# A change to a kernel

A Trainium2 kernel in raw Bass. Each change is traced through the code before it is run; then its result is given, and at the end why.

## The inputs

From the reference program:

~~~python
kernel_name = 'mk_seq_preln_d1_jaxref_r4_938cf9'
~~~

The reference program's inputs, by name, type and shape:

~~~text
L0_attn_hidden_states: float32 [8, 512, 512]
L0_attn_wq_a: float32 [384, 512]
L0_attn_q_norm_w: float32 [384]
L0_attn_wq_b: float32 [3072, 384]
L0_attn_wkv_a: float32 [192, 512]
L0_attn_kv_norm_w: float32 [128]
L0_attn_wkv_b: float32 [4096, 128]
L0_attn_wo: float32 [512, 2048]
L0_ffn_gate_w: float32 [512, 1536]
L0_ffn_up_w: float32 [512, 1536]
L0_ffn_down_w: float32 [1536, 512]
L0_ffn_gate_scale: float32 [1536]
L0_ffn_up_scale: float32 [1536]
L0_ffn_down_scale: float32 [512]
~~~

## The kernel

This version passes the check below. Parts that the changes do not touch are left out, as marked.

~~~python
from contextlib import ExitStack
import concourse.bass as bass
import numpy as np
from concourse import mybir
F32 = mybir.dt.float32
F16 = mybir.dt.float16
F8 = mybir.dt.float8e4
I32 = mybir.dt.int32
U16 = mybir.dt.uint16
ALU = mybir.AluOpType
ACT = mybir.ActivationFunctionType
AX_X = mybir.AxisListType.X
P = 128
B, S, H = 8, 512, 512
NH = 16
QL, KL = 384, 128
DN, DR, DV = 128, 64, 128
DQK = DN + DR
FF = 1536
NT = S // P
NK = H // P
NQ = QL // P
NF = FF // P
# ... lines 24 to 26 left out
XS = 2.0**6
WS = 2.0**8
QS = 2.0**6
# ... lines 30 to 37 left out
PROJ = 1.0 / (XS * WS)
# ... lines 39 to 53 left out
N_CT = NH + 1
B_PLAIN = 2
N_DUO = NH // 2 - 1
HB = H // 2
N_BLK = 7
W_B11, W_B21, W_T1, W_T2, W_T3, W_T4, W_B22 = range(N_BLK)
N_EARLY = 4
X_E1, X_O1, X_O2, X_S3, X_S1, X_S2, X_S4 = range(N_BLK)
# ... lines 62 to 65 left out
N_ROT = 2 * NT
N_ROT_FFN = 5
NS = 2.0**13
# ... lines 69 to 71 left out
def build(nc, x, w_a, w_pe, w_nope, w_k, w_v, w_o, norm_cols, kv_norm_row, w_ffn,
          gate_scale, up_scale, down_scale, ident_d, cos_d, sin_d, out):
    ctx = ExitStack()
    with ctx:
# ... lines 76 to 103 left out
        esum = sb("esum", [P, 2, NT], F32)
# ... lines 105 to 127 left out
        P32 = carve(o_pbuf, F32, NT, S)
# ... lines 129 to 138 left out
        CT = carve(o_misc + 4608, F16, 2, S)
# ... lines 140 to 142 left out
        KRAW = carve(o_q, F32, NT, KL + DR)
# ... lines 144 to 156 left out
        QPE = carve(o_qpe, F16, NH, NT, 2 * DR)
        QN = carve(o_qpe + 9728, F32, NT, QL)
# ... lines 159 to 172 left out
        XT1 = carve(o_xn, F16, 2, NT, NK, P)
        STG = carve(o_xt, F16, 2, NT, H)
# ... lines 175 to 179 left out
        X32 = duo[:, 2 * n_blk:4 * n_blk].bitcast(F32).rearrange("p (m n) -> p m n", m=N_BLK)
        XP = [duo[:, (4 + 2 * q) * n_blk:(6 + 2 * q) * n_blk].rearrange("p (a m n) -> p a m n", a=2, m=N_BLK)
              for q in range(2)]
        assert 8 * n_blk == 2 * N_DUO * 2 * H
        T32 = carve(o_misc, F32, 4, HB)
        XE = carve(o_misc, F32, 2, HB)
        dsum_duo = sb("dsum_duo", [P, 2, NT], F32)
        rden_duo = sb("rden_duo", [P, 2, NT], F32)
# ... lines 188 to 205 left out
        bank = [ctx.enter_context(nc.psum_tensor(f"bank{i}", [P, 512], F32)) for i in range(4, 8)]
        SC = ctx.enter_context(nc.psum_tensor("scores", [P, 4, 512], F32))
        BQ, BC, BO, BT = bank
        OBANK = (BO, BT, BC, BO)
        OBANK_END = (BO, BT, BC, BQ)
        VBANK_END = ((BQ[:, :], BC[:, :]), (SC[:, 0], SC[:, 1]))
# ... lines 212 to 217 left out
        DBANK = (BO, BT, BC)
        def order_of_duo(b, j):
# ... lines 220 to 225 stand in the diff
            return SC[:, n, :] if n < 4 else bank[n - 4][:, :]
# ... lines 227 to 257 left out
        def tile(t):
            return slice(t * P, (t + 1) * P)
        def mul3(pe, dst, ls, rs, first, last):
            pe.matmul(dst, lhsT=ls(0), rhs=rs(0), start=first, stop=False)
            pe.matmul(dst, lhsT=ls(0), rhs=rs(1), start=False, stop=False)
            return pe.matmul(dst, lhsT=ls(1), rhs=rs(0), start=False, stop=last)
# ... lines 264 to 274 left out
        def rot_buf(a, n):
# ... lines 276 to 282 stand in the diff
        SETUP_N = N_W + N_VO_SETUP
# ... lines 284 to 292 left out
        def _(sp):
# ... lines 294 to 318 left out
                sp.sem_inc(s["turn"])
# ... lines 320 to 323 left out
                sp.sem_inc(s["turn"])
# ... lines 325 to 329 left out
                sp.sem_inc(s["turn"])
# ... lines 331 to 349 left out
                    sp.sem_inc(s["turn"])
# ... lines 351 to 357 left out
            def next_input(b):
                sp.wait_ge(s["qkv"], (b + 1) * 2 * NT)
                if isinstance(b, int) and b == 0:
                    sp.wait_ge(s["qpel"], N_ROT)
                    sp.wait_ge(s["ab_lo"], N_AB - N_AB_FIRST)
                for half in range(2):
                    two = slice(2 * half, 2 * half + 2)
                    sp.dma_start(XN[:, two], xb[bass.ds(b + 1, 1), :, two].rearrange("a p t d -> (a p) t d")).then_inc(
                        s["ld_x"], 16)
            def turn_input(b, p, stg):
                sp.wait_ge(s["xs"], (b + 1) * 2 * NT)
                for half in range(2):
                    two = slice(2 * half, 2 * half + 2)
# ... lines 371 to 376 stand in the diff
                    sp.wait_ge(s[made], a * NT + 2 * half + 2)
                    sp.sem_inc(s["turn"])
                    sp.dma_start_transpose(QT[:, p, two].rearrange("p t k q -> p (t k) q"),
                                           query_halves(a)[:, p, two, :].rearrange("p t n -> p (t n)")).then_inc(qt_t[half], 16)
# ... lines 381 to 383 left out
                sp.sem_inc(s["turn"])
# ... lines 385 to 388 left out
                sp.sem_inc(s["turn"])
# ... lines 390 to 399 left out
            def early_blocks(b, j):
# ... lines 401 to 403 left out
                else:
                    sp.wait_ge(s["outp"], order_of_duo(b, j - 1) + N_EARLY)
                sp.dma_start(WB[:, :, 0:N_EARLY], w_duo[j, :, :, 0:N_EARLY]).then_inc(s["w_early"], 16)
            def late_blocks(b, j):
# ... lines 408 to 414 stand in the diff
                    if i == 6:
                        sp.wait_ge(s["qpel"], (b + 1) * N_ROT)
                    if i == 1:
                        sp.wait_ge(s["rot"], (b + 1) * 2 * N_ROT)
# ... lines 419 to 431 left out
                            sums_of_blocks(i // 2 - 2)
# ... lines 433 to 442 stand in the diff
                    sums_of_blocks(N_DUO - 1)
                sp.wait_ge(s["ctp"], (b + 1) * N_CT)
                sp.dma_start(DSC, down_scale.rearrange("(a d) -> a d", a=1).broadcast_to((P, H))).then_inc(s["ld_dsc"], 16)
# ... lines 446 to 448 left out
                        weight_chunk(c)
# ... lines 450 to 455 stand in the diff
                        weight_chunk(NC_HEADS + 4)
# ... lines 457 to 490 left out
            output_matrix(2)
# ... lines 492 to 499 stand in the diff
            def absorbed_weights(m):
# ... lines 501 to 606 left out
            def scores(b, pair, par):
# ... lines 608 to 621 left out
                for t in range(NT):
                    dst = SC[:, t, :]
                    pe.matmul(dst, lhsT=Q1[:, par, tile(t)], rhs=KA[:, :], start=False, stop=False)
                    mul3(pe, dst, lambda p: QA[:, par, p, tile(t)], lambda p: KT[:, p, :], False, True).then_inc(s["sp"], 1)
            def values(b, pair, par, dst=BC):
                g, n = b * NH + pair * 2 + par, b * N_CT + pair * 2 + par
# ... lines 628 to 633 stand in the diff
                        pe.wait_ge(s["outr"], b * (NH * NT))
                elif not (isinstance(g, int) and g == 0 or dst is BQ):
                    pe.wait_ge(s["outr"], g * NT)
# ... lines 637 to 644 left out
            def values_by_halves(b, par, dsts, ready=(), halves=range(2)):
                for half in halves:
                    pe.wait_ge(p_t[par][half], (b + 1) * (NH // 2) * 32)
                    if half < len(ready):
                        pe.wait_ge(*ready[half])
                    cols, two = slice(2 * half * P, 2 * half * P + 2 * P), slice(2 * half, 2 * half + 2)
                    for j in range(NT):
                        for m, (p, q) in enumerate(((0, 0), (1, 0), (0, 1))):
                            r = pe.matmul(dsts[half][:, cols], lhsT=KV[:, p, j, :], rhs=PT[:, par, q, two, j, :],
                                          start=(j == 0 and m == 0), stop=(j == NT - 1 and m == 2))
                    r.then_inc(s["ctp"], 1)
# ... lines 656 to 662 stand in the diff
                before = order_of_head(b, h)
# ... lines 664 to 674 left out
            def end_of_attention(b):
                final = NH // 2 - 1
                scores(b, final, 0)
                values(b, final - 1, 0)
# ... lines 679 to 688 stand in the diff
                duo_late(b, N_DUO - 1)
                last = ((s["ph"], ph + 1), (s["ph"], ph + 2))
# ... lines 691 to 693 left out
            def project_out(b, pair, par):
# ... lines 695 to 699 left out
                final = isinstance(h, int) and h == NH - 1
                n = b * N_CT + h + 1
                for t in range(NT):
                    if t == 0:
                        pe.wait_ge(s["cth"], n)
                        pe.wait_ge(s["ctl"], n)
# ... lines 706 to 716 stand in the diff
                    for m, (p, q) in enumerate(((0, 0), (0, 1), (1, 0))):
# ... lines 718 to 736 stand in the diff
            def duo_late(b, j):
                n, base = (b - B_PLAIN) * N_DUO + j + 1, order_of_duo(b, j)
                pe.wait_ge(s["w_late"], 16 * n)
                pe.wait_ge(s["outr"], base + 4)
# ... lines 741 to 746 stand in the diff
                if i >= 2:
# ... lines 748 to 756 stand in the diff
                return (pair, 0) if par else (pair - 1, 1)
            def head_step(b, pair, par, first=False, ahead=True, weights=False):
# ... lines 759 to 769 left out
            def attention(b, last, first):
                base = b * NH
# ... lines 772 to 798 left out
                final = NH // 2 - 1
# ... lines 800 to 810 left out
                pe.wait_ge(s["xt1"], (b + 1) * 64)
# ... lines 812 to 828 stand in the diff
                pe.wait_ge(s["ph"], ph + 2)
# ... lines 830 to 843 left out
            def ffn(b, last, first):
# ... lines 845 to 873 left out
                def down(c):
# ... lines 875 to 877 left out
                    for t in range(NT):
                        for p in range(2):
                            m = pe.matmul(SC[:, t, :], lhsT=FU[:, c % 4, p, tile(t)], rhs=WD[:, c, :],
                                          start=(c == 0 and p == 0), stop=(c == NF - 1 and p == 1))
                        if c == NF - 1:
# ... lines 883 to 895 stand in the diff
                        if c == NF - 1 or t == 2:
                            m.then_inc(s["dn"], 1)
# ... lines 898 to 921 left out
                for c in range(1, NF):
                    if c == 1 and not last:
# ... lines 924 to 936 stand in the diff
                down(NF - 2)
                absorb(1, (b + 1) * NH + 1)
                down(NF - 1)
            def batch(b, last, first=False):
                attention(b, last, first)
                ffn(b, last, first)
# ... lines 943 to 953 left out
        def _(act):
            def absorbed_hi(m):
                act.wait_ge(s["ab_psum"], m + 1)
                _, _, src, dst, scale = ab_step(m)
                act.activation(dst(0), by_head(src), ACT.Copy, scale=scale).then_inc(s["w_hi"], 1)
            def absorbed_copy(m):
# ... lines 960 to 962 left out
                _, _, src, _, scale = ab_step(m)
# ... lines 964 to 1024 left out
            def rot_hi(a, n):
                half, t = n // NT, n % NT
                act.wait_ge(s["rot"], a * 2 * N_ROT + 2 * n + 2)
                act.activation(QPE[:, half * 8:half * 8 + 8, t, DR * (t % 2):DR * (t % 2) + DR],
                               rot_buf(a, n).rearrange("p (h d) -> p h d", h=NH // 2), ACT.Copy).then_inc(s["qpeh"], 1)
            def setup_queries_and_keys():
# ... lines 1031 to 1054 left out
                    absorbed_both(m)
                rot_hi(0, 4)
# ... lines 1057 to 1064 stand in the diff
                    if landed is not None and t % 2 == 0:
                        act.wait_ge(p_t[par][t // 2], landed)
                    act.activation(P32[:, t, :], SC[:, t, :], ACT.Exp, scale=EXP_SCALE, bias=shift[:, t:t + 1],
                                   accum_out=esum[:, par, t:t + 1]).then_inc(s["ex"], 1)
                    act.activation(PH[:, par, t, :], SC[:, t, :], ACT.Exp, scale=EXP_SCALE,
                                   bias=shift[:, t:t + 1]).then_inc(s["ph"], 1)
            def probs_divided(b, i):
                g, par, n = b * NH + i, i % 2, (b - B_PLAIN) * (2 * N_DUO) + i
                for t in range(NT):
# ... lines 1074 to 1076 left out
                    act.activation(P32[:, t, :], SC[:, t, :], ACT.Exp, scale=EXP_SCALE, bias=shift[:, t:t + 1],
                                   accum_out=esum[:, par, t:t + 1]).then_inc(s["ex"], 1)
                for t in range(NT):
                    if t % 2 == 0:
                        act.wait_ge(s["rdn"], 2 * n + 1 + t // 2)
# ... lines 1082 to 1096 stand in the diff
                if weights:
# ... lines 1098 to 1103 left out
            def sum_hi(j):
                act.wait_ge(s["t_sum"], 10 * (j + 1))
                act.wait_ge(s["outp"], (NH + 2 * j + 2) * NT)
                act.wait_ge(s["t_plain"], 16 * 3 * (j + 1))
                act.activation(WVO[:, 2 * j].rearrange("p a n -> p (a n)"), T32.rearrange("p m n -> p (m n)"),
                               ACT.Copy).then_inc(s["t_hi"], 1)
            def context_hi(b, i):
                j = i // 2
# ... lines 1112 to 1123 stand in the diff
                if not first:
# ... lines 1125 to 1149 left out
                elif plain:
                    for i in range(2, NH - 2):
# ... lines 1152 to 1154 left out
                        if 7 <= i < 7 + NT:
                            next_rows_hi(b, i - 7)
                else:
# ... lines 1158 to 1174 stand in the diff
                        round_rest(chunk_of(i))
# ... lines 1176 to 1228 left out
            def batch(b, last, first=False, plain=False):
                attention(b, last, first, plain)
                ffn(b, last, first)
# ... lines 1232 to 1261 left out
        def _(dve):
            def split_lo(dst, src, scale, hi):
                return dve.scalar_tensor_tensor(out=dst, in0=src, scalar=scale, in1=hi, op0=ALU.mult, op1=ALU.subtract)
# ... lines 1265 to 1352 left out
            def next_rows(b, t):
                if t == 0:
                    dve.wait_ge(s["ln1_chain"], (b + 1) * LN1_N)
                dve.tensor_scalar(XN[:, t, :], XN[:, t, :], mv[:, t, 0:1], rs_x[:, t:t + 1], ALU.subtract,
                                  ALU.mult).then_inc(s["x32"], 1)
# ... lines 1358 to 1393 left out
            def rot_lo(a, n):
                half, t = n // NT, n % NT
                heads = slice(half * 8, half * 8 + 8)
                dve.wait_ge(s["qpeh"], a * N_ROT + n + 1)
                hi, lo = (slice(DR * o, DR * o + DR) for o in (t % 2, 1 - t % 2))
                dve.tensor_tensor(QPE[:, heads, t, lo], rot_buf(a, n).rearrange("p (h d) -> p h d", h=NH // 2),
                                  QPE[:, heads, t, hi], ALU.subtract).then_inc(s["qpel"], 1)
# ... lines 1401 to 1450 left out
            def context(n, cols, src=BC):
                dve.wait_ge(s["ctp"], n + 1)
                dve.tensor_scalar(CT[:, 0, cols], src[:, cols], CS, None, ALU.mult).then_inc(s["cth"], 1)
                dve.wait_ge(s["cth"], n + 1)
                split_lo(CT[:, 1, cols], src[:, cols], CS, CT[:, 0, cols]).then_inc(s["ctl"], 1)
            def add_out(g, t, banks=OBANK, by=rden):
                done = g * NT if g < B_PLAIN * NH else order_of_head(g // NH, g % NH)
                if t == 0:
                    dve.wait_ge(s["rden"], sums_done(g))
                    if g >= B_PLAIN * NH:
                        dve.wait_ge(s["outr"], done)
                dve.wait_ge(s["outp"], done + t + 1)
                dve.scalar_tensor_tensor(out=XR[:, t, :], in0=banks[t][:, :], scalar=by[:, t:t + 1],
                                         in1=XR[:, t, :], op0=ALU.mult, op1=ALU.add).then_inc(s["outr"], 1)
            def reciprocals(b, i):
                g, par = b * NH + i, i % 2
# ... lines 1467 to 1474 stand in the diff
                dve.wait_ge(s["ctp"], n + 1)
                k = (b - B_PLAIN) * N_DUO + j
# ... lines 1477 to 1481 left out
                dve.tensor_scalar(x, BC[:, :].rearrange("p (m n) -> p m n", m=2), 1.0 / NS, None,
                                  ALU.mult).then_inc(s["cth"], 1)
            def context_lo(b, i):
                j, par = i // 2, i % 2
# ... lines 1486 to 1495 stand in the diff
                    dve.wait_ge(s["ld_res"], b * 16 + 16)
                dve.wait_ge(s["outp"], base + k + 1)
# ... lines 1498 to 1503 left out
                dve.scalar_tensor_tensor(out=to, in0=DBANK[bk][:, :].rearrange("p (t n) -> p t n", t=2),
                                         scalar=1.0 / (KS * VS), in1=to, op0=ALU.mult, op1=ALU.add).then_inc(s["outr"], 1)
# ... lines 1506 to 1512 stand in the diff
                if i >= 2:
# ... lines 1514 to 1530 stand in the diff
                    round_chunk(chunk)
# ... lines 1532 to 1551 left out
            def attention(b, last, first):
                base = b * NH
# ... lines 1554 to 1568 left out
                elif b < B_PLAIN:
                    head_step(1, b, 1)
                    for n in range(N_ROT_FFN + 1, N_ROT):
                        rot_lo(b, n)
                else:
# ... lines 1574 to 1588 stand in the diff
                    if not first and 7 <= i < 7 + NT:
                        next_rows(b, i - 7)
            def end_of_attention(b):
                g, u, n = b * NH + NH - 1, b + 1, b * N_CT + NH - 1
                cols = [slice(2 * half * P, 2 * half * P + 2 * P) for half in range(2)]
# ... lines 1594 to 1599 left out
                def norm(half):
                    two = (2 * half, 2 * half + 1)
# ... lines 1602 to 1611 left out
                duo_adds(b, N_DUO - 2, (0,))
                context_lo(b, NH - 4)
# ... lines 1614 to 1624 stand in the diff
                duo_adds(b, N_DUO - 1, (0, 1, 2, 3, 4, 5))
# ... lines 1626 to 1641 left out
            def last_of_attention(b, first):
# ... lines 1643 to 1658 left out
                    output_lo(NH - 1)
# ... lines 1660 to 1666 stand in the diff
                        add_out(g - 2, t)
                if first:
                    clip_chunk(chunk_of(NH - 2))
# ... lines 1670 to 1677 stand in the diff
                half_context = lambda half: context(n + half, slice(2 * half * P, 2 * half * P + 2 * P),
# ... lines 1679 to 1702 left out
            def ffn(b, last, first):
# ... lines 1704 to 1714 left out
                for c in range(NF):
# ... lines 1716 to 1727 left out
                        continue
# ... lines 1729 to 1734 stand in the diff
                    if c == 5:
# ... lines 1736 to 1743 left out
                for t in range(NT):
# ... lines 1745 to 1752 stand in the diff
                    qa_lo((b + 1) * NH + 1, 1)
            def batch(b, last, first=False):
                attention(b, last, first)
                if last:
                    end_of_attention(b)
                else:
                    last_of_attention(b, first)
                ffn(b, last, first)
# ... lines 1761 to 1780 left out
        def _(pool):
# ... lines 1782 to 1787 left out
                pool.tensor_tensor(rq[:, :, 0], by_cos[:, :, 0], by_sin[:, :, 1], ALU.subtract).then_inc(s["rot"], 1)
                pool.tensor_tensor(rq[:, :, 1], by_sin[:, :, 0], by_cos[:, :, 1], ALU.add).then_inc(s["rot"], 1)
# ... lines 1790 to 1828 left out
                    pool.sem_inc(s["turn"])
# ... lines 1830 to 1832 left out
                pool.sem_inc(s["turn"])
                pool.tensor_copy(stg[:, 0, t, :], XN[:, t, :]).then_inc(s["xs"], 1)
                pool.wait_ge(s["xs"], n + 1)
                pool.tensor_tensor(stg[:, 1, t, :], XN[:, t, :], stg[:, 0, t, :], ALU.subtract).then_inc(s["xs"], 1)
            def next_rows_lo(b, t):
                pool.wait_ge(s["x32"], b * NT + t + 1)
                pool.wait_ge(s["xs"], b * 2 * NT + 2 * t + 1)
                pool.tensor_tensor(STG[:, 1, t, :], XN[:, t, :], STG[:, 0, t, :], ALU.subtract).then_inc(s["xs"], 1)
# ... lines 1841 to 1863 left out
            def block_sums_lo(j):
                pool.wait_ge(s["t_hi"], j + 1)
                flat = lambda h: WVO[:, 2 * j + h].rearrange("p a n -> p (a n)")
                pool.tensor_tensor(flat(1), T32.rearrange("p m n -> p (m n)"), flat(0), ALU.subtract).then_inc(s["t_lo"], 1)
            def head_divided(b, i):
# ... lines 1869 to 1884 stand in the diff
                    if i == 0:
# ... lines 1886 to 1899 stand in the diff
                    if after:
# ... lines 1901 to 1908 left out
            def context_sums_rest(b, j):
                k = (b - B_PLAIN) * (5 * N_DUO) + 5 * j
                pool.wait_ge(s["outp"], b * (NH * NT) + max(0, 8 * j - 8))
                pool.wait_ge(s["x_sum"], k + 4)
                pool.sem_inc(s["turn"])
                pool.tensor_copy(XP[j % 2][:, 0, X_S3:], X32[:, X_S3:]).then_inc(s["x_sum"], 1)
                pool.wait_ge(s["x_sum"], k + 5)
                pool.tensor_tensor(XP[j % 2][:, 1, X_S3:], X32[:, X_S3:], XP[j % 2][:, 0, X_S3:],
                                   ALU.subtract).then_inc(s["x_lo"], 1)
            def attention(b, last, first, plain):
                base = b * NH
# ... lines 1920 to 1924 left out
                for i in range(NH):
# ... lines 1926 to 1939 left out
                    if first and 1 <= i < NC_HEADS - 1:
# ... lines 1941 to 1951 stand in the diff
                for c in range(NF):
# ... lines 1953 to 1965 left out
            def batch(b, last, first=False, plain=False):
                attention(b, last, first, plain)
                ffn(b, last, first)
# ... lines 1969 to 2030 left out
~~~

## The check

Each version is built for the chip and then run in the instruction-level simulator with its race detector on. The run must end, and the outputs must be finite and agree with the reference within bounds. A version can fail by a data race, a semaphore race, a deadlock, NaN or inf, wrong values, a read of memory that it has not written, or a refusal by the build. The simulator fills memory that was never written with NaN and refuses most reads of bytes that still belong to an earlier tile. The race detector takes semaphore waits and drains, with what follows from them, as order. Queue order serves between TensorE's matmuls and transposes, except in the row-tile case below; on another engine it does not order a compute instruction's write after an earlier compute instruction's read, whatever the distance. It also counts as data races, when nothing orders them, two engines on one PSUM bank and 32-partition quadrant, reads included; two matmuls from different row tiles of one tiling mode into one bank and quadrant; and two Pool instructions in which different Q7 cores both read or both write the same 16 partitions, the cores being counted from each operand's start partition. A wait on an engine's compute instruction covers its earlier compute instructions. Most reads of SBUF or PSUM bytes last written under another tensor's name are refused, padding included.

## Change 1, to the kernel above

~~~diff
--- before.py
+++ after.py
@@ -220,6 +220,13 @@
             return b * (NH * NT) + 8 * j + (NT if j == N_DUO - 1 else 0)
         def order_of_head(b, h):
             return b * (NH * NT) + (8 * (N_DUO - 1) if h == NH - 2 else (NH - 1) * NT)
+        N_TWO = 3
+        STG_STEPS = (4, 6, 8, 10)
+        TURN_STEPS = {7: (0, 0), 9: (1, 0), 11: (0, 1), 12: (1, 1)}
+        def by_pool(b, i, t):
+            return (b - B_PLAIN) * (2 * N_DUO + N_TWO) + (2 * i + t - 1 if i < N_TWO else i + N_TWO + 1)
+        def by_act(b, i, t):
+            return (b - B_PLAIN) * (6 * N_DUO - N_TWO) + (2 * i if i < N_TWO else 3 * i - N_TWO) + t + 1
         def halves_landed(b, i):
             return (b * (NH // 2) + i // 2) * 32
         def any_bank(n):
@@ -276,7 +283,9 @@
             if n < N_ROT_FFN:
                 return ROT_FFN[:, n % 2]
             return (ROT_FIRST if isinstance(a, int) and a == 0 else ROT_HEADS)[:, n % 2]
-        LAST_DOWNS = [(NF - 2, 0), (NF - 2, 1), (NF - 2, 2), (NF - 1, 0), (NF - 1, 1), (NF - 2, 3), (NF - 1, 2), (NF - 1, 3)]
+        FIRST_DOWNS = [(NF - 4, 0), (NF - 4, 1)]
+        LAST_DOWNS = [(NF - 3, 0), (NF - 3, 1), (NF - 3, 2), (NF - 4, 2), (NF - 2, 0), (NF - 2, 1), (NF - 2, 2),
+                      (NF - 1, 0), (NF - 1, 1), (NF - 1, 2), (NF - 4, 3), (NF - 3, 3), (NF - 2, 3), (NF - 1, 3)]
         block = ctx.enter_context(nc.Block())
         N_A, N_PE, N_AB, N_AB_FIRST = NK, NQ, NH // 4 * NQ, NQ
         N_W = N_A + N_PE + N_AB_FIRST
@@ -371,6 +380,12 @@
                     sp.sem_inc(s["turn"])
                     sp.dma_start_transpose(XT1[:, p, two].rearrange("p t k q -> p (t k) q"),
                                            stg[:, p, two, :].rearrange("p t h -> p (t h)")).then_inc(s["xt1"], 16)
+            def turn_input_part(b, p, half):
+                two = slice(2 * half, 2 * half + 2)
+                sp.wait_ge(s["xs"], b * 2 * NT + 4 + 2 * p + 4 * half - 2 * p * half)
+                sp.sem_inc(s["turn"])
+                sp.dma_start_transpose(XT1[:, p, two].rearrange("p t k q -> p (t k) q"),
+                                       STG[:, p, two, :].rearrange("p t h -> p (t h)")).then_inc(s["xt1"], 16)
             def query_rows(a, half):
                 two = slice(2 * half, 2 * half + 2)
                 for p, made in enumerate(("qsh", "qsl")):
@@ -408,7 +423,7 @@
                 if j > 0:
                     sp.wait_ge(s["outp"], order_of_duo(b, j - 1) + 8)
                 sp.dma_start(WB[:, :, N_EARLY:], w_duo[j, :, :, N_EARLY:]).then_inc(s["w_late"], 16)
-            def batch(b, last, first=False, plain=False):
+            def batch(b, last, first=False, plain=False, ahead=True):
                 base = b * NH
                 stg = STG_FIRST if first else STG
                 for i in range(NH):
@@ -433,10 +448,12 @@
                     if i == (0 if plain else 1) and not first:
                         sp.wait_ge(s["stored"], b * (16 * NT))
                         sp.dma_start(XR, xb[bass.ds(b, 1)].rearrange("a p t d -> (a p) t d")).then_inc(s["ld_res"], 16)
-                    if i == (1 if plain and not first else 2) and not last:
+                    if plain and i == (2 if first else 1):
                         next_input(b)
-                    if i in (11, 12) and not last:
+                    if plain and i in (11, 12):
                         turn_input(b, i - 11, stg)
+                    if not plain and not last and i in TURN_STEPS:
+                        turn_input_part(b, *TURN_STEPS[i])
                     if first and 1 <= i <= NC_HEADS - 2:
                         weight_chunk(chunk_of(i) + 2)
                 if plain and not first:
@@ -450,6 +467,8 @@
                 if not first and not last:
                     early_blocks(b + 1, 0)
                     late_blocks(b + 1, 0)
+                    if ahead:
+                        next_input(b + 1)
                 if not last:
                     query_rows(b + 1, 0)
                     if first:
@@ -492,8 +511,9 @@
             output_matrix(3)
             batch(0, False, first=True, plain=True)
             batch(1, False, plain=True)
-            with sp.Fori(B_PLAIN, B - 1) as b:
+            with sp.Fori(B_PLAIN, B - 2) as b:
                 batch(b, False)
+            batch(B - 2, False, ahead=False)
             batch(B - 1, True)
         @block.tensor
         def _(pe):
@@ -628,6 +648,7 @@
                 if b >= B_PLAIN and dst is BC:
                     h = pair * 2 + par
                     pe.wait_ge(s["cth"], n)
+                    pe.wait_ge(s["ctl"], n)
                     if h >= 3:
                         pe.wait_ge(s["outr"], order_of_duo(b, (h - 3) // 2) + (2 if h % 2 else 8))
                     else:
@@ -656,7 +677,7 @@
             def last_values(b):
                 late = b >= B_PLAIN
                 values_by_halves(b, 1, VBANK_LATE if late else VBANK_LAST, (
-                    (s["ctl"], b * N_CT + NH - 1),
+                    (s["outr"], order_of_duo(b, N_DUO - 1)) if late else (s["ctl"], b * N_CT + NH - 1),
                     (s["ph"], (b * NH + NH - 1) * NT + 3) if late else (s["outr"], (b * NH + NH - 2) * NT + 3)))
             def end_project_out(b, k, half):
                 h = NH - 2 + k
@@ -679,10 +700,9 @@
                 duo_early(b, N_DUO - 2)
                 scores(b, final, 1)
                 values(b, final - 1, 1)
+                ph = (b * NH + NH - 1) * NT
+                values_by_halves(b, 0, (BQ[:, :], BQ[:, :]), ((s["qal"], b * NH + NH),))
                 duo_late(b, N_DUO - 2)
-                ph = (b * NH + NH - 1) * NT
-                values_by_halves(b, 0, VBANK_END[0], ((s["qal"], b * NH + NH),
-                                                      (s["outr"], order_of_duo(b, N_DUO - 2) + 8)))
                 end_project_out(b, 0, 0)
                 end_project_out(b, 0, 1)
                 duo_early(b, N_DUO - 1)
@@ -706,11 +726,11 @@
                     if t == 2 and final:
                         pe.wait_ge(s["cth"], n + 1)
                         pe.wait_ge(s["ctl"], n + 1)
-                    if b >= B_PLAIN:
+                    if b >= B_PLAIN and (t < 3 or final):
                         pe.wait_ge(s["outr"], order_of_head(b, h) + (t - 2 if t < 3 else 1))
-                    elif t == 3:
+                    elif b < B_PLAIN and t == 3:
                         pe.wait_ge(s["outr"], g * NT + 1)
-                    mul3(pe, OBANK[t][:, :], lambda p: CT[:, p, tile(t)], w, True, True).then_inc(s["outp"], 1)
+                    mul3(pe, (OBANK_END if b >= B_PLAIN and not final else OBANK)[t][:, :], lambda p: CT[:, p, tile(t)], w, True, True).then_inc(s["outp"], 1)
             def duo_product(j, x, w, k, start):
                 for t in range(2):
                     dst = DBANK[k][:, t * HB:(t + 1) * HB]
@@ -718,19 +738,21 @@
                         r = pe.matmul(dst, lhsT=XP[j % 2][:, p, x, tile(t)], rhs=WB[:, q, w, :],
                                       start=(start and t == 0 and m == 0), stop=(m == 2), skip_group_check=True)
                 return r
-            def duo_early(b, j, parts=(0, 1)):
+            def duo_early(b, j, parts=range(N_EARLY)):
                 n, base = (b - B_PLAIN) * N_DUO + j + 1, order_of_duo(b, j)
                 for k, (x, w, bk, start) in enumerate(EARLY):
-                    if (k > 0) not in parts:
+                    if k not in parts:
                         continue
                     if k == 0:
                         pe.wait_ge(s["w_early"], 16 * n)
                         pe.wait_ge(s["ctl"], b * N_CT + 2 * j + 2)
-                        pe.wait_ge(s["outr"], base)
+                        pe.wait_ge(s["outr"], base - (3 if j == N_DUO - 1 else 0))
                     if x == X_S1:
                         pe.wait_ge(s["x_lo"], n)
                     if x == X_O1:
                         pe.wait_ge(s["cth"], b * N_CT + min(2 * j + 3, 2 * N_DUO))
+                        pe.wait_ge(s["ctl"], b * N_CT + min(2 * j + 3, 2 * N_DUO))
+                        pe.wait_ge(s["outr"], base - (1 if j == N_DUO - 1 else 0))
                     if x == X_S2:
                         pe.wait_ge(s["outr"], base + 1)
                     duo_product(j, x, w, bk, start).then_inc(s["outp"], 1)
@@ -741,6 +763,7 @@
                 for k, (x, w, bk, start) in enumerate(LATE):
                     if x == X_O2:
                         pe.wait_ge(s["cth"], b * N_CT + min(2 * j + 4, 2 * N_DUO))
+                        pe.wait_ge(s["ctl"], b * N_CT + min(2 * j + 4, 2 * N_DUO))
                     duo_product(j, x, w, bk, start).then_inc(s["outp"], 2 if x == X_S3 else 1)
             def duo_step(b, i):
                 scores(b, i // 2, i % 2)
@@ -748,9 +771,11 @@
                     values(b, i // 2 - 1, i % 2)
                 if i >= 4 and i % 2 == 0:
                     duo_early(b, (i - 4) // 2, (0,))
+                if i == 5:
+                    duo_early(b, 0, (2, 3))
                 absorb(i + 2, b * NH + i + 2)
                 if i >= 4 and i % 2 == 0:
-                    duo_early(b, (i - 4) // 2, (1,))
+                    duo_early(b, (i - 4) // 2, (1,) if i == 4 else (1, 2, 3))
                 elif i >= 5:
                     duo_late(b, (i - 5) // 2)
             def before(pair, par):
@@ -812,17 +837,18 @@
                 pe.wait_ge(s["qal"], base + NH)
                 latent("q", 0)
                 if b >= B_PLAIN:
-                    duo_early(b, N_DUO - 2, (1,))
+                    duo_early(b, N_DUO - 2, (1, 2, 3))
                 scores(b, final, 1)
                 if first:
                     pe.wait_ge(s["w_lo"], N_W + NH)
                 if b >= B_PLAIN:
                     values(b, final - 1, 1)
-                    duo_late(b, N_DUO - 2)
                 else:
                     project_out(b, final - 1, 1)
                 pe.wait_ge(s["lat"], lat + 1)
                 values(b, final, 0, BQ)
+                if b >= B_PLAIN:
+                    duo_late(b, N_DUO - 2)
                 ph = (base + NH - 1) * NT
                 pe.wait_ge(s["ph"], ph + 1)
                 latent("k", 0)
@@ -883,13 +909,11 @@
                             m.then_inc(s["dn"], 1)
                     if c < NF - 1:
                         m.then_inc(s["dn"], 1)
-                def last_downs():
-                    pe.wait_ge(s["fh"], b * NF + NF - 1)
-                    pe.wait_ge(s["fl"], b * NF + NF - 1)
-                    for c, t in LAST_DOWNS:
-                        if (c, t) == (NF - 1, 0):
-                            pe.wait_ge(s["fh"], b * NF + NF)
-                            pe.wait_ge(s["fl"], b * NF + NF)
+                def downs_by_tile(order):
+                    for c, t in order:
+                        if t == 0:
+                            pe.wait_ge(s["fh"], b * NF + c + 1)
+                            pe.wait_ge(s["fl"], b * NF + c + 1)
                         for p in range(2):
                             m = pe.matmul(SC[:, t, :], lhsT=FU[:, c % 4, p, tile(t)], rhs=WD[:, c, :], start=False,
                                           stop=(c == NF - 1 and p == 1))
@@ -924,13 +948,15 @@
                         pe.wait_ge(s["lat"], (b + 1) * (2 * NT) + 2 * NT)
                     if c > 1 or not last:
                         gate_up(c)
-                    if c >= 2:
+                    if last and c == NF - 2:
+                        downs_by_tile(FIRST_DOWNS)
+                    elif c >= 2 and not (last and c == NF - 1):
                         down(c - 2)
                     if not last:
                         if CHUNK_ROT <= c < CHUNK_ROT + N_ROT_FFN:
                             rotated_ahead(b + 1, c - CHUNK_ROT)
                 if last:
-                    last_downs()
+                    downs_by_tile(LAST_DOWNS)
                     return
                 pe.wait_ge(s["gt"], (b + 1) * NF)
                 absorb(0, (b + 1) * NH)
@@ -1057,8 +1083,10 @@
             def qa_hi(g, par):
                 act.wait_ge(s["qap"], g + 1)
                 act.activation(QA[:, par, 0, :], BQ[:, :], ACT.Copy, scale=QDOWN).then_inc(s["qah"], 1)
-            def probs(g, par, first, landed=None):
+            def probs(g, par, first, landed=None, context_of=None):
                 for t in range(NT):
+                    if t == NT - 1 and context_of is not None:
+                        context_hi(*context_of)
                     act.wait_ge(s["shift"], NT * g + t + 1)
                     if not first and t % 2 == 0:
                         act.wait_ge(s["pl"], 2 * g - 1 + t // 2)
@@ -1082,15 +1110,15 @@
                         if i >= 2:
                             act.wait_ge(p_t[par][t // 2], halves_landed(b, i))
                     act.wait_ge(s["ex"], NT * g + t + 1)
-                    if t == NT - 1:
-                        act.wait_ge(s["nm3"], n + 1)
+                    if t == NT - 1 or t == NT - 2 and i < N_TWO:
+                        act.wait_ge(s["nm3"], by_pool(b, i, t))
                         act.activation(PH[:, par, t, :], P32[:, t, :], ACT.Copy).then_inc(s["ph"], 1)
                     else:
                         act.activation(PH[:, par, t, :], P32[:, t, :], ACT.Copy,
                                        scale=rden_duo[:, par, t:t + 1]).then_inc(s["ph"], 1)
                         act.activation(P32[:, t, :], P32[:, t, :], ACT.Copy,
                                        scale=rden_duo[:, par, t:t + 1]).then_inc(s["nm"], 1)
-                    if t == 1 and i >= 2:
+                    if t == 0 and i >= 2:
                         context_hi(b, i - 2)
             def head_step(i, base, par, chunk=None, weights=False):
                 g = base + i
@@ -1112,12 +1140,17 @@
                 act.wait_ge(s["cth"], b * N_CT + i + 1)
                 if i % 2 == 0:
                     act.wait_ge(s["outp"], b * (NH * NT) + max(0, 8 * j - 8))
-                    act.activation(XP[j % 2][:, 0, X_E1], XE[:, 0], ACT.Copy).then_inc(s["x_hi"], 1)
+                    act.activation(XP[j % 2][:, 0, X_E1], BC[:, 0:HB], ACT.Copy, scale=1.0 / NS).then_inc(s["x_hi"], 1)
                 else:
                     x = slice(X_O1, X_O2 + 1)
-                    act.activation(XP[j % 2][:, 0, x], X32[:, x], ACT.Copy).then_inc(s["x_hi"], 1)
+                    act.activation(XP[j % 2][:, 0, x], BC[:, :].rearrange("p (m n) -> p m n", m=2), ACT.Copy,
+                                   scale=1.0 / NS).then_inc(s["x_hi"], 1)
             def next_rows_hi(b, t):
                 act.wait_ge(s["x32"], b * NT + t + 1)
+                if t == 0:
+                    act.wait_ge(s["qpel"], (b + 1) * N_ROT)
+                else:
+                    act.wait_ge(s["xs"], b * 2 * NT + 2 * t)
                 act.activation(STG[:, 0, t, :], XN[:, t, :], ACT.Copy).then_inc(s["xs"], 1)
             def attention(b, last, first, plain):
                 base = b * NH
@@ -1158,17 +1191,16 @@
                     for i in range(2, NH - 2):
                         probs_divided(b, i)
                         qa_hi(base + i + 2, i % 2)
-                        if i < 2 + N_ROT - N_ROT_FFN - 1:
-                            rot_hi(b, N_ROT_FFN - 1 + i)
-                        if 7 <= i < 7 + NT and not last:
-                            next_rows_hi(b, i - 7)
+                        if i in STG_STEPS and not last:
+                            next_rows_hi(b, STG_STEPS.index(i))
                 for k in range(2):
                     i = NH - 2 + k
                     if first and k == 0:
                         output_hi(i)
-                    probs(base + i, k, False, None if plain else halves_landed(b, i))
-                    if not plain:
-                        context_hi(b, i - 2)
+                    if plain:
+                        probs(base + i, k, False)
+                    else:
+                        probs(base + i, k, False, halves_landed(b, i), (b, i - 2))
                     if first and k == 0:
                         output_hi(NH - 1)
                         round_half(chunk_of(i))
@@ -1467,8 +1499,10 @@
                 for half in range(2):
                     two = slice(2 * half, 2 * half + 2)
                     dve.wait_ge(s["ex"], NT * g + 2 * half + 2)
-                    dve.tensor_scalar(dsum_duo[:, par, two], esum[:, par, two], 1.0 / NS, None, ALU.mult).then_inc(s["dsn"], 1)
-                    dve.wait_ge(s["dsn"], ((b - B_PLAIN) * (2 * N_DUO) + i) * 2 + half + 1)
+                    for t in (2 * half, 2 * half + 1):
+                        dve.tensor_scalar(dsum_duo[:, par, t:t + 1], esum[:, par, t:t + 1], 1.0 / NS, None,
+                                          ALU.mult).then_inc(s["dsn"], 1)
+                    dve.wait_ge(s["dsn"], ((b - B_PLAIN) * (2 * N_DUO) + i) * 4 + 2 * half + 2)
                     dve.reciprocal(rden_duo[:, par, two], dsum_duo[:, par, two]).then_inc(s["rdn"], 1)
             def context_rows(b, i):
                 n, j, par = b * N_CT + i, i // 2, i % 2
@@ -1486,10 +1520,10 @@
                 dve.wait_ge(s["x_hi"], (b - B_PLAIN) * 2 * N_DUO + i + 1)
                 if par:
                     x = slice(X_O1, X_O2 + 1)
-                    dve.tensor_tensor(XP[j % 2][:, 1, x], X32[:, x], XP[j % 2][:, 0, x], ALU.subtract).then_inc(s["ctl"], 1)
-                else:
-                    dve.tensor_tensor(XP[j % 2][:, 1, X_E1], XE[:, 0], XP[j % 2][:, 0, X_E1],
-                                      ALU.subtract).then_inc(s["ctl"], 1)
+                    split_lo(XP[j % 2][:, 1, x], BC[:, :].rearrange("p (m n) -> p m n", m=2), 1.0 / NS,
+                             XP[j % 2][:, 0, x]).then_inc(s["ctl"], 1)
+                else:
+                    split_lo(XP[j % 2][:, 1, X_E1], BC[:, 0:HB], 1.0 / NS, XP[j % 2][:, 0, X_E1]).then_inc(s["ctl"], 1)
             def add_block(b, j, k):
                 base = order_of_duo(b, j)
                 if j == 0 and k == 0:
@@ -1506,7 +1540,7 @@
             def duo_adds(b, j, ks):
                 for k in ks:
                     add_block(b, j, k)
-            def duo_step(b, i, part=None):
+            def duo_step(b, i):
                 g = b * NH + i
                 maxima(g)
                 reciprocals(b, i)
@@ -1514,17 +1548,15 @@
                     context_rows(b, i - 2)
                 if i >= 4 and i % 2 == 0:
                     duo_adds(b, (i - 4) // 2, (0,))
+                if i == 5:
+                    duo_adds(b, 0, (2, 3))
                 if i >= 2:
                     context_lo(b, i - 2)
-                if part in (0, 1, 2):
-                    next_norm(b, part)
                 if i >= 4 and i % 2 == 0:
-                    duo_adds(b, (i - 4) // 2, (1, 2, 3))
+                    duo_adds(b, (i - 4) // 2, (1,) if i == 4 else (1, 2, 3))
                 elif i >= 5:
                     duo_adds(b, (i - 5) // 2, (4, 5, 6, 7))
                 qa_lo(g + 2, i % 2)
-                if part in (2, 3):
-                    next_norm(b, part + 1)
             def head_step(i, b, par, ahead=True, chunk=None, part=None, weights=False, rot=None):
                 g, n = b * NH + i, b * N_CT + i
                 if chunk is not None:
@@ -1574,15 +1606,11 @@
                     if b == B_PLAIN:
                         dve.wait_ge(s["t_out"], 16 * N_DUO)
                     duo_step(b, 1)
-                start = 4 if first or b >= B_PLAIN else 3
+                start = 4 if first else 3
                 for i in range(2, NH - 2):
                     part = i - start if 0 <= i - start < 4 and not last else None
                     if b >= B_PLAIN:
-                        duo_step(b, i, part)
-                        if i < 2 + N_ROT - N_ROT_FFN - 1:
-                            rot_lo(b, N_ROT_FFN - 1 + i)
-                        if 7 <= i < 7 + NT and not last:
-                            next_rows(b, i - 7)
+                        duo_step(b, i)
                         continue
                     head_step(i, b, i % 2, chunk=chunk_of(i) if first else None, part=part,
                               weights=first, rot=N_ROT_FFN + 2 if first and i == 2 else None)
@@ -1614,11 +1642,12 @@
                 duo_adds(b, N_DUO - 2, (1, 2, 3))
                 maxima(g)
                 context_rows(b, NH - 3)
-                duo_adds(b, N_DUO - 2, (4, 5, 6, 7))
                 context_lo(b, NH - 3)
                 sums_of_head(g - 1, 0)
+                dve.wait_ge(s["ctp"], n + 1)
                 for half in range(2):
-                    context(n - 1 + half, cols[half], VBANK_END[0][half])
+                    context(n - 1 + half, cols[half], BQ)
+                duo_adds(b, N_DUO - 2, (4, 5, 6, 7))
                 for t in range(NT):
                     add_out(g - 1, t, OBANK_END)
                 sums_of_head(g, 1, rden_end)
@@ -1660,7 +1689,6 @@
                 maxima(g)
                 if b >= B_PLAIN:
                     context_rows(b, NH - 3)
-                    duo_adds(b, N_DUO - 2, (4, 5, 6, 7))
                     context_lo(b, NH - 3)
                 else:
                     for t in range(NT):
@@ -1670,8 +1698,10 @@
                     join_chunk(chunk_of(NH - 2))
                 sums_of_head(g - 1, 0)
                 context(n - 1, slice(0, S), BQ)
+                if b >= B_PLAIN:
+                    duo_adds(b, N_DUO - 2, (4, 5, 6, 7))
                 for t in range(NT):
-                    add_out(g - 1, t)
+                    add_out(g - 1, t, OBANK if b < B_PLAIN else OBANK_END)
                 sums_of_head(g, 1)
                 if first:
                     round_chunk(chunk_of(NH - 1))
@@ -1729,6 +1759,17 @@
                     n = c - CHUNK_ROT
                     if c < 3:
                         latents_norm(b + 1, c)
+                    if 1 <= b < B - 2:
+                        if c in (2, 3):
+                            next_norm(b + 1, c - 2)
+                        if c == 4:
+                            next_norm(b + 1, 2)
+                            next_norm(b + 1, 3)
+                        if c == 5:
+                            next_norm(b + 1, 4)
+                        if c in (10, 11):
+                            for t in range(3) if c == 10 else (3,):
+                                next_rows(b + 1, t)
                     if c in (3, 4):
                         queries_lo(b + 1, 2 * c - 6)
                         queries_lo(b + 1, 2 * c - 5)
@@ -1745,8 +1786,7 @@
                     dve.wait_ge(s["dn"], b * (NF - 1 + NT) + NF - 1 + t + 1)
                     dve.scalar_tensor_tensor(out=YT[:, t], in0=SC[:, t, :], scalar=1.0 / FS, in1=DSC, op0=ALU.mult,
                                              op1=ALU.mult).then_inc(s["yt"], 1)
-                if last:
-                    for t in range(2, NT):
+                    if last and t >= 2:
                         dve.wait_ge(s["yt"], b * NT + t + 1)
                         dve.tensor_tensor(XR[:, t, :], XR[:, t, :], YT[:, t], ALU.add).then_inc(s["yv"], 1)
                 if not last:
@@ -1869,16 +1909,16 @@
                 g, par, n = b * NH + i, i % 2, (b - B_PLAIN) * (2 * N_DUO) + i
                 pool.wait_ge(s["ex"], NT * g + NT)
                 pool.wait_ge(s["rdn"], 2 * n + 2)
-                t = NT - 1
-                pool.tensor_tensor(P32[:, t, :], P32[:, t, :], rden_duo[:, par, t:t + 1].broadcast_to((P, S)),
-                                   ALU.mult).then_inc(s["nm3"], 1)
+                for t in (NT - 2, NT - 1) if i < N_TWO else (NT - 1,):
+                    pool.tensor_tensor(P32[:, t, :], P32[:, t, :], rden_duo[:, par, t:t + 1].broadcast_to((P, S)),
+                                       ALU.mult).then_inc(s["nm3"], 1)
                 if i >= 3 and i % 2:
                     context_sums(b, (i - 3) // 2)
                 for half in range(2):
                     two = slice(2 * half, 2 * half + 2)
-                    pool.wait_ge(s["nm"], 3 * n + 2 + half)
+                    pool.wait_ge(s["nm"], by_act(b, i, 2 if half and i >= N_TWO else 1))
                     if half:
-                        pool.wait_ge(s["nm3"], n + 1)
+                        pool.wait_ge(s["nm3"], by_pool(b, i, NT - 1))
                     pool.wait_ge(s["ph"], NT * g + 2 * half + 2)
                     pool.tensor_tensor(PL[:, par, two, :], P32[:, two, :], PH[:, par, two, :],
                                        ALU.subtract).then_inc(s["pl"], 1)
@@ -1886,14 +1926,25 @@
                         rotate(b, N_ROT_FFN + 1 + half)
                 if i >= 3 and i % 2:
                     context_sums_rest(b, (i - 3) // 2)
+                if i in (1, 2):
+                    rotated_halves(b, N_ROT_FFN + i)
+            def rotated_halves(a, n):
+                half, t = n // NT, n % NT
+                heads = slice(half * 8, half * 8 + 8)
+                hi, lo = (slice(DR * o, DR * o + DR) for o in (t % 2, 1 - t % 2))
+                raw = rot_buf(a, n).rearrange("p (h d) -> p h d", h=NH // 2)
+                pool.wait_ge(s["rot"], a * 2 * N_ROT + 2 * n + 2)
+                pool.sem_inc(s["turn"])
+                pool.tensor_copy(QPE[:, heads, t, hi], raw).then_inc(s["qpeh"], 1)
+                pool.wait_ge(s["qpeh"], a * N_ROT + n + 1)
+                pool.tensor_tensor(QPE[:, heads, t, lo], raw, QPE[:, heads, t, hi], ALU.subtract).then_inc(s["qpel"], 1)
             def last_heads(b, i):
                 g, par = b * NH + i, i % 2
                 head(g, par, (0,))
                 if par:
                     context_sums(b, N_DUO - 1)
+                    context_sums_rest(b, N_DUO - 1)
                 head(g, par, (1,))
-                if par:
-                    context_sums_rest(b, N_DUO - 1)
             def context_sums(b, j):
                 k, n = (b - B_PLAIN) * (5 * N_DUO) + 5 * j, b * N_CT + 2 * j
                 def step(to, x, y, op, after):
@@ -1941,11 +1992,13 @@
                         join_chunk(chunk_of(i))
                     if first and i == NC_HEADS:
                         join_chunk(chunk_of(i - 1))
-                    if 0 <= i - start < NT and not last:
+                    if plain and 0 <= i - start < NT:
                         if first:
                             next_norm(b, i - start, stg)
                         else:
                             next_rows_lo(b, i - start)
+                    if not plain and not last and i in STG_STEPS:
+                        next_rows_lo(b, STG_STEPS.index(i))
             def ffn(b, last, first):
                 if not last:
                     keys_rotate(b + 1)
~~~

### Trace

1. The hunks in order.
- New `by_pool`/`by_act` count `nm3` and `nm`. `STG_STEPS` and `TURN_STEPS` schedule STG and XT1.
- FIRST_DOWNS and LAST_DOWNS reorder the final `dn` work on SC.
- SP: `turn_input_part` (xs, xt1), `next_input(b + 1)` moved into the ffn (XN, ld_x), and the loop split at B - 2.
- PE: `values` also waits `ctl`. Half 0 of the late last values waits outr. The end batch puts both halves of head 14 in BQ. Head 14 projects through OBANK_END. `duo_early` is split, and `duo_late` comes after the BQ values.
- ACT: `context_hi` reads BC, runs at t == 0 or before the last tile, and the rotations leave ACT. `next_rows_hi` gains waits.
- DVE: `dsn` is per tile, `context_lo` reads BC, adds are reordered, and norms and `next_rows` move to the ffn.
- Pool: two tiles for i < 3, `rotated_halves` on QPE, and `context_sums_rest` earlier.

2. Do the new counts close? ACT increments `nm` for t = 0,1 when i < 3, and for t = 0,1,2 otherwise. Before head 3 that is 6, and `3*3-3` = 6. Per batch it is 6 + 33 = 39 = `6*7-3`. Pool increments `nm3` twice for i < 3: head 0 gives 1,2, head 2 gives 5,6, head 3 gives `3+3+1` = 7, head 13 gives 17. Per batch `2*7+3` = 17. ACT's wait for t = 2 at head 0 is `by_pool` = 1. Pool's wait at half 1 is `by_act(b,i,1)` when t = 2 is Pool's own, plus `nm3`. `dsn` has four increments a head, and the wait `*4 + 2*half + 2` gives 2 and 4. All agree.

3. Can `xs` be met by the wrong increment? ACT's hi(t) waits `b*8 + 2t` for t > 0, and Pool's lo(t) waits `b*8 + 2t + 1`. The two alternate strictly. `turn_input_part` waits 4, 6, 8, 8 for (0,0), (1,0), (0,1), (1,1). Value 4 means lo(1) is done, made at step 6 and used at SP step 7. Value 8 comes at step 10 and is used at 11. `xt1` still gets 4 x 16 = 64. hi(0) waits `qpel` = (b+1)*8, which Pool reaches at i = 2.

4. Rotations: Pool takes n = 6, 7 at i = 1, 2, matching the removed ACT pair (4+2, 4+3). Are `qpeh` increments from ACT (n = 5) and Pool (n = 6) ordered? Pool at the end of i = 1 has waited `ph` of head 1 from ACT and `rdn` of head 1 from DVE. Each covers the earlier instructions of its engine. Where n = 5 is made in late batches is left out; it belongs before these heads, since the removed code began at n = 6 in step 2. Pool's operands are SBUF, so they are legal.

5. Bank BC. ACT and DVE now both read it after `context_rows`. ACT waits `cth` = i + 1, and DVE's `context_lo` waits `x_hi`, so the two do not read together. A later writer, `values`, waits `pe.wait_ge(s["ctl"], n)`. `duo_early` at X_O1 waits ctl 2j+3, and `duo_late` at X_O2 waits 2j+4. The EARLY table is left out. `values` for odd h needs only outr base + 2, while X_S2 reuses a bank after base + 1, so products 2 and 3 are not in BC. Hence `duo_early(b, 0, (2, 3))` after `values` of head 3 does not overwrite it, nor do DVE's adds 2, 3 collide with ACT's BC read. Adds 0 between `context_rows` and `context_lo` use the bank of product 0, which must differ likewise.

6. Trip i = 4: PE does products 0 and 1, DVE adds 0 and 1. At i = 5, values of head 3 wait base + 2, which is reached. Products 2, 3 follow with x_lo from Pool's step 3, DVE adds 2, 3, and the late products wait base + 4. At i = 6 products 1, 2, 3 run together. No cycle appears: `context_hi(i - 2)` at ACT t = 0 needs DVE's `context_rows`, which needs `ex` of this head, already complete, PE's values of i - 2 and, after the first duo, Pool's `x_sum` or `x_lo` of the duo before.

7. Head 14, ordinary late batch. `values(b, 7, 0, BQ)` precedes `duo_late(5)`. DVE does context 14 and then adds 4..7, in the same order. `project_out` waits 46, 47, 48 for BO, BT, BC, while t = 3 goes to BQ with no outr wait; `ctl` at t = 0 shows BQ was read. DVE adds with OBANK_END, the same banks. `duo_early(6)` waits base - 3 = 49 for BO and base - 1 = 51 at O1, after BC's add. The last values' half 0 waits 52, so BQ's fourth add is finished. The earlier alternative wait `(NH - 2) * NT + 3` in plain batches shows head 14's projection comes before it.

8. Last batch: both halves of head 14 are written to BQ, half 0 after `qal` 16. The second `start=True` clears bits, not data, and half 0 has finished accumulating. DVE waits `ctp` n + 1 = 16 before reading either half, so PE and DVE do not meet. The removed outr wait of duo 5 + 8 also protected `end_project_out`, whose body is mostly left out. It holds `before = order_of_head(b, h)` = 48, which can only serve outr waits, so tiles in BO, BT, BC appear guarded by it. This remains partly unseen.

9. Last ffn: down(7) is at c = 9, FIRST_DOWNS at c = 10, none at c = 11. The two lists cover chunks 8..11 by four tiles once each. Each chunk's t = 0 takes its fh/fl wait (9 for chunk 8, 12 for chunk 11). `dn` reaches 8 before chunk 11 needs slot 3, then 9, 10, 11 at the t = 2 products of 9, 8, 10. After that 12..15 mark final tiles 0..3. Tile 3's adds of chunks 8, 9, 10 precede (11, 3), and DVE waits 12 + t. Closed.

10. The moved input. SP issues `next_input(b + 1)` for b = 1..5, and `ahead=False` skips 6. DVE norms for b + 1 run under `1 <= b < B - 2`, the same 1..5. `b == B_PLAIN` inside DVE's code shows b is a Python number there. Parts 0..4 all run, then rows 0..2 at c = 10 and row 3 at c = 11. `x32` is ready for step 4. `next_input` waits qkv (b+2)*8, and `latents_norm(b + 1, 2)` precedes `next_norm` at c = 2. Whether XN shares bytes with an ffn buffer, and what SP waits for before it, are left out. `query_rows` for c = 3, 4 already sat behind the same SP lines, which speaks against a late wait there.

11. `context_sums_rest` before Pool's second half of head 15: it needs outp 40 and x_sum, whose producers do not need that half. ACT's `context_hi(13)` before tile 3 waits cth 14, given after `maxima(g)`, which needs only the scores. No cycle.

12. Weighing: no fault is established. The riskiest new access is ACT's and DVE's direct read of BC, closed by the `ctl` waits in `values`, `duo_early` and `duo_late`. What is left open is the unseen body of `end_project_out` and the placement of XN. The forecast is a pass, with a race as the main alternative.

Verdict before the run: it passes the check (chance of passing: 75 in 100).

### Result

The version passed the check.

## Why change 1 passed

A near version failed with a data race:

~~~text
PsumBankConflict: PSUM bank conflict (core 0): DVE READ(bank5) and the earlier Activation READ(bank5) both use PSUM bank 1, partitions 0-31, and nothing orders them: the earlier instruction is Activation instruction #606 and engine DVE is only synchronized with Activation instructions through #603.
Prior Instruction I-17442 : ACT Activation wait:S[outp]>=R[Activation_tmp_17439] out=[dt.float16@WVO_set+7168:[[16384, 128], [1, 256]]] in=[dt.float32@bank5_set:[[512, 128], [1, 256]], 0, 0.0001220703125, 0] func=ActivationFunctionType.Copy  update:S[x_hi]++1
[cut]
~~~

From that version to this one (the hunks that bear on the fault; 7 others are left out):

~~~diff
--- before.py
+++ after.py
@@ -1136,5 +1138,5 @@
             def context_hi(b, i):
                 j = i // 2
-                act.wait_ge(s["ctp"], b * N_CT + i + 1)
+                act.wait_ge(s["cth"], b * N_CT + i + 1)
                 if i % 2 == 0:
                     act.wait_ge(s["outp"], b * (NH * NT) + max(0, 8 * j - 8))
~~~

The easiest place to break is bank BC, which ACT and DVE now both read. In the near version `context_hi` waited `act.wait_ge(s["ctp"], b * N_CT + i + 1)`. `context_rows` on DVE is released by the same matmul count, `dve.wait_ge(s["ctp"], n + 1)`, so both engines could read BC together. The message shows this: `bank5` is BC, the ACT copy reads `[1, 256]` with scale 0.0001220703125 = 1/`NS`, and it updates `x_hi`, so it is the even-head copy into `X_E1`. The DVE read is likely that of `context_rows`; its instruction is cut.

Here `act.wait_ge(s["cth"], b * N_CT + i + 1)` makes ACT start after the DVE read that increments `cth`. `context_lo` then waits `x_hi`, so DVE's second read follows ACT's. `values` waits `cth` and `ctl` before PE rewrites BC. The chain is DVE, ACT, DVE, PE.

The deciding rule is that two engines on one bank and quadrant need an order, reads against reads included. The message states it, and the Trainium skill's PSUM page says such reads raise `PSUM_COLLISION` on trn2 and mostly return wrong data. A chip run of either version is not run.

The trace in hindsight. The forecast was right. Step 5 decided it: ACT's `cth` wait and DVE's `x_hi` wait keep the two reads of BC apart, which is the order the near version lacked. Step 4 rested on an unseen place for rotation n = 5, steps 5 and 6 on the left-out EARLY table, steps 7 and 8 on `VBANK_LATE` and the body of `end_project_out`, and step 10 on the bytes of XN and on reading `b == B_PLAIN` as proof of a Python number. For this checker, the pass settles the doubts about `end_project_out` and XN.

To carry over. When a second engine starts to read a PSUM bank directly, check that each pair of reads on the two engines is ordered, here by a semaphore from the other reader; a wait on the matmul that filled the bank releases both at once.
